# A change to a kernel

A Trainium2 kernel in raw Bass. Each change is traced through the code before it is run; then its result is given, and at the end why.

## The inputs

From the reference program:

~~~python
kernel_name = 'mk_recurrent_d2_jaxref_r4_bf0de0'
~~~

The reference program's inputs, by name, type and shape:

~~~text
L0_attn_x: float32 [4, 2048, 256]
L0_attn_Wqkv: float32 [768, 256]
L0_attn_Wout: float32 [256, 256]
L0_ffn_weight_fp8: float32 [256, 256]
L0_ffn_bias: float32 [256]
L0_ffn_input_scale: float32 [1]
L0_ffn_weight_scale: float32 [1]
L1_attn_wq: float32 [256, 256]
L1_attn_bq: float32 [256]
L1_attn_wk: float32 [256, 256]
L1_attn_bk: float32 [256]
L1_attn_wv: float32 [256, 256]
L1_attn_bv: float32 [256]
L1_attn_wo: float32 [256, 256]
L1_attn_bo: float32 [256]
L1_ffn_wg: float32 [256, 8]
L1_ffn_w1: float32 [8, 256, 1024]
L1_ffn_b1: float32 [8, 1024]
L1_ffn_w2: float32 [8, 1024, 256]
L1_ffn_b2: float32 [8, 256]
~~~

## The kernel

This version passes the check below. Parts that the changes do not touch are left out, as marked.

~~~python
from contextlib import ExitStack
import numpy as np
import concourse.bass as bass
from concourse import mybir
ALU = mybir.AluOpType
ACT = mybir.ActivationFunctionType
AX = mybir.AxisListType.X
F32 = mybir.dt.float32
F32R = mybir.dt.float32r
BF16 = mybir.dt.bfloat16
F8 = mybir.dt.float8e4
I32 = mybir.dt.int32
U32 = mybir.dt.uint32
P = 128
B, M, D = 4, 2048, 256
T = B * M
H, HD = 16, 16
SEG, DIL, BLK = 512, 8, 64
NSEG = T // SEG
SPB = M // SEG
# ... lines 21 to 23 left out
TT = SEG // P
NT = T // P
E, TOPK, HID = 8, 2, 1024
CAP = TOPK * ((T + E - 1) // E)
NSLOT = E * CAP
SCALE = HD ** -0.5
# ... lines 30 to 32 left out
G = 4
NG = H // G
# ... lines 35 to 38 left out
PART = 2
HALF = P // 2
PAIRS = G // 2
STACK = 3 * HD
# ... lines 43 to 48 left out
class Events:
    def __init__(self, nc, ctx, prefix, counts, dma, bare=()):
        self.bare = bare
        self.k, self.unit, self.sem = {}, {}, {}
        for name, k in counts.items():
            self.k[name], self.unit[name] = k, 16 if name in dma else 1
            self.sem[name] = ctx.enter_context(nc.semaphore(f"{prefix}_{name}"))
    def start(self, e):
        for name, s in self.sem.items():
            if name not in self.bare:
                e.sem_inc(s, self.unit[name])
    def at(self, name, n, j):
        return (n * self.k[name] + j + (name not in self.bare)) * self.unit[name]
    def wait(self, e, name, n, j):
        e.wait_ge(self.sem[name], self.at(name, n, j))
    def done(self, ins, name):
        return ins.then_inc(self.sem[name], self.unit[name])
class Steps:
    def __init__(self, e, sem, base, ev=None):
        self.e, self.sem, self.base, self.n, self.ev = e, sem, base, 0, ev
        self.last, self.seen = None, {}
    def then(self, ins):
        self.n += 1
        self.last = self.sem, self.base + self.n
        return ins.then_inc(self.sem, 1)
    def mark(self, ins, name, step=None):
        self.seen[name] = self.seen.get(name, 0) + 1
        self.last = self.ev.sem[name], self.ev.at(name, self.at if step is None else step, self.seen[name])
        return self.ev.done(ins, name)
    def step(self, n):
        self.at, self.seen = n, {}
# ... lines 80 to 83 left out
def layers_phase(nc, io, dram):
    with ExitStack() as ctx:
        def sb(name, shape, dt=F32):
            return ctx.enter_context(nc.sbuf_tensor("a_" + name, shape, dt))
        def ps(name, shape, dt=F32):
            return ctx.enter_context(nc.psum_tensor("a_" + name, shape, dt))
        ident = sb("ident", [P, P])
# ... lines 91 to 148 left out
        ob = ps("ob", [P, SEG])
        NP0 = H // 2
        counts = dict(
            var=1, rstd=1, xn=1, tr=1, trc=2, q=1, qc=1, kv=1, kvc=1, ff=2, ffc=2, quant=1, clip=1, round=2, wide=3,
            s=NP0, shift=NP0, wexp=NP0, pv=NP0, oc=4, ot=4, norm=4, ytr=1, ytc=2,
            so=2, sog=2, ez=2, gate=1, x1=1, x1_out=1,
            var1=1, rstd1=1, xn1=1, xn1_out=1, tr1=1, tr1c=2, pj=4, pjc=4, rot=1, rot1=1, p1=1, p2=1,
            qk_out=4 * PART, vj=4, vjc=4, lc=4, v_out=NG, l_out=1)
        counts.update(x_in0=1, x_in1=1)
        ev = Events(nc, ctx, "a", counts, {"x_in0", "x_in1", "x1_out", "xn1_out", "qk_out", "v_out", "l_out"})
# ... lines 159 to 185 left out
        with nc.Block() as block:
            @block.sync
            def _(sp):
                loads = [
                    (ident[:], io["c_ident"]), (headmask[:], io["c_headmask"]),
# ... lines 191 to 205 left out
                def load(b, c, m):
                    src = io["x"][bass.ds(b, 1), c * SEG:(c + 1) * SEG, :]
                    ev.done(sp.dma_start(x[:, c % 2], src.rearrange("o (t p) d -> p (o t) d", p=P)), f"x_in{c % 2}")
# ... lines 209 to 212 left out
                def store_layer1(b, c, n):
# ... lines 214 to 216 left out
                    for i in range(PART):
# ... lines 218 to 223 left out
                    for hg in range(NG):
                        dst = dram["v"][bass.ds(b * NG + hg, 1), c * SEG:(c + 1) * SEG, :]
                        ev.done(sp.dma_start(dst.rearrange("o (t p) w -> p (o t) w", p=P),
                                             v32[:, :, hg * G:(hg + 1) * G, :].rearrange("p t h w -> p t (h w)")),
# ... lines 228 to 230 left out
                def first():
# ... lines 232 to 243 left out
                turns(sp, first, both, lambda: store_layer1(B - 1, SPB - 1, NSEG - 1))
                for name in ("x1_out", "xn1_out", "qk_out", "v_out", "l_out"):
                    sp.wait_ge(ev.sem[name], 16 * (NSEG * counts[name] + 1))
            @block.gpsimd
            def _(pool):
# ... lines 249 to 274 left out
                def first():
# ... lines 276 to 296 left out
                turns(pool, first, both, second)
            @block.tensor
            def _(pe):
                pe.wait_ge(consts, 16 * NCONST)
                pe.wait_ge(ready, 1)
                def turn_tokens(src, name):
                    for k in range(DC):
                        for t in range(TT):
                            last = pe.transpose(tb[:, k, t * P:(t + 1) * P], src[:, t, k * P:(k + 1) * P], ident[:])
# ... lines 306 to 310 left out
                def keys(m):
# ... lines 312 to 317 left out
                    for half in range(2):
                        for k in range(DC):
                            last = pe.matmul(kv[half * KN:(half + 1) * KN, D:2 * D], xnT[:, k, ::DIL],
# ... lines 321 to 338 left out
                def values(m, p):
                    ev.wait(pe, "wexp", m, p + 1)
                    if p % 2 == 0:
                        ev.wait(pe, "oc", m, p // 2)
                    r = (p % 2) * 2 * HW
                    ev.done(pe.matmul(ob[r:r + 2 * HW, :], vbd[:, p, :], wexp[:, p % 2, :], start=True, stop=True), "pv")
                def turn(m, g):
                    ev.wait(pe, "oc", m, g + 1)
                    ev.wait(pe, "norm", m, g)
                    for t in range(TT):
                        last = pe.transpose(kv[:, t * P:(t + 1) * P], oT[:, g % 2, t * P:(t + 1) * P], ident[:])
                    ev.done(last, "ot")
# ... lines 351 to 364 left out
                def project(m):
# ... lines 366 to 369 left out
                    for f in range(2):
# ... lines 371 to 374 left out
                        ev.done(last, "so")
# ... lines 376 to 431 left out
            def _(act):
# ... lines 433 to 437 left out
                def out_copy(m, g):
                    ev.wait(act, "pv", m, 2 * g + 2)
                    ev.wait(act, "ot", m, max(g - 1, 0))
                    ev.done(act.activation(oT[:, g % 2, :], ob[:], ACT.Copy), "oc")
# ... lines 442 to 452 left out
                def part0(n):
# ... lines 454 to 456 left out
                    ev.done(act.activation(part[0][:], rot[:], ACT.Copy), "p1")
# ... lines 458 to 463 left out
                def turn_both(m, n):
# ... lines 465 to 469 left out
                    ev.done(act.activation(square[:], clipped[:], ACT.Square), "wide")
# ... lines 471 to 475 left out
                    ev.done(act.activation(xq[:], coarse[:], ACT.Copy), "wide")
                    ev.wait(act, "round", m, 2)
                    act.sem_inc(passed, 1)
                    ev.done(act.activation(doubled[:], half8[:], ACT.Copy, scale=2.0), "wide")
                    for p in range(NP0):
                        ev.wait(act, "shift", m, p + 1)
                        ev.wait(act, "pv", m, max(p - 1, 0))
                        ev.done(act.activation(wexp[:, p % 2, :], shifted[:, p % 2, :], ACT.Exp, scale=SCALE), "wexp")
# ... lines 484 to 495 left out
                    def half_tanh(f):
# ... lines 497 to 499 left out
                        ev.done(act.activation(ez[:, 2 * f:2 * f + 2], z[:, 2 * f:2 * f + 2], ACT.Tanh, scale=0.5), "ez")
                    half_tanh(0)
                    ev.wait(act, "ytr", m, 1)
                    ev.wait(act, "so", m, 0)
# ... lines 504 to 515 left out
            def _(dve):
# ... lines 517 to 523 left out
                setup.then(dve.tensor_tensor(wf_rest[:], wf[:], wf_piece[0][:], ALU.subtract))
# ... lines 525 to 527 left out
                setup.then(dve.tensor_tensor(wf_piece[2][:], wf_rest[:], wf_piece[1][:], ALU.subtract))
# ... lines 529 to 536 left out
                def find_norm(st, src, i, n, var):
                    for t in range(TT):
                        st.then(dve.bn_stats(stats[:, i, t, :], src[:, t, :]))
# ... lines 540 to 549 left out
                def norm_tokens(st, src, dst, i, n, rs, done):
                    ev.wait(dve, rs, n, 1)
                    for t in range(TT):
                        last = dve.tensor_scalar(dst[:, t, :], src[:, t, :], mv[:, i, t, 0:1],
                                                 rstd[:, i, t:t + 1], ALU.subtract, ALU.mult)
# ... lines 555 to 568 left out
                def quantise_rest(st, m):
                    ev.wait(dve, "wide", m, 3)
# ... lines 571 to 573 left out
                def block_diagonal(st, m):
                    ev.wait(dve, "kv", m, 1)
                    ev.wait(dve, "pv", m, 0)
# ... lines 577 to 583 left out
                def shift(st, m, p):
# ... lines 585 to 587 left out
                    st.then(dve.tensor_reduce(keymax[:, p % 2, :], blocks, AX, ALU.max))
                    st.settle()
                    st.mark(dve.tensor_tensor(
                        shifted[:, p % 2, :].rearrange("p (n q) -> p n q", q=BLK), blocks,
                        keymax[:, p % 2, :].unsqueeze(2).to_broadcast([P, NBLK, BLK]), ALU.subtract), "shift", m)
                def normalise(st, m, g):
                    ev.wait(dve, "ot", m, g + 1)
# ... lines 595 to 601 left out
                    out = y[:, :, g * G * HD:(g + 1) * G * HD].rearrange("p t (h d) -> p t h d", d=HD)
                    st.mark(dve.tensor_tensor(
                        out, turned[:, :, :, 0:HD], rden[:].unsqueeze(3).to_broadcast([P, TT, G, HD]), ALU.mult),
                        "norm", m)
                def residual(st, c, m, n, ahead):
# ... lines 607 to 616 left out
                    if ahead:
                        normed_tokens(st, m + 1, *ahead, 1)
# ... lines 619 to 624 left out
                    for f in range(2):
                        ev.wait(dve, "so", m, f + 1)
# ... lines 627 to 632 left out
                def rotate(st, n, c):
                    cos, sin = rotary(c)
                    ev.wait(dve, "pjc", n, 4)
                    ev.wait(dve, "p1", n, 0)
# ... lines 637 to 639 left out
                    st.mark(dve.tensor_tensor(rot[:, :, 0, :], rot[:, :, 0, :], prod[:], ALU.subtract), "rot", n)
                def rest(st, n):
                    ev.wait(dve, "p1", n, 1)
                    st.mark(dve.tensor_tensor(part[1][:], rot[:], part[0][:].bitcast(F32), ALU.subtract), "p2", n)
# ... lines 644 to 658 left out
                def turn_both(st, m, c1, n, c, ahead):
# ... lines 660 to 668 left out
                    for p in range(NP0):
# ... lines 670 to 679 left out
                        if ahead and p == NORM_AT:
                            normed_tokens(st, m + 1, *ahead, 0)
                    residual(st, c1, m, n, ahead)
                def first():
# ... lines 684 to 687 left out
                    assert st.n == FIRST_STEPS, ("first", st.n)
                def both(b, c):
                    n = b * SPB + c
                    st = Steps(dve, dve_step, FIRST_STEPS + n * TURN_STEPS, ev)
                    st.last = ev.sem["x1"], ev.at("x1", n, 1)
# ... lines 693 to 697 left out
                def second():
                    n = NSEG - 1
                    st = Steps(dve, dve_step, FIRST_STEPS + n * TURN_STEPS - NORM_STEPS, ev)
                    st.last = ev.sem["x1"], ev.at("x1", n, 1)
# ... lines 702 to 709 left out
                turns(dve, first, both, second)
class Route:
    def __init__(self, nc, ctx, io, dram, keep, inside, totals):
        def sb(name, shape, dt=F32):
            return ctx.enter_context(nc.sbuf_tensor("r_" + name, shape, dt))
        def sem(name):
            return ctx.enter_context(nc.semaphore("r_" + name))
        KT = TOPK * NT
        before = sb("before", [P, P], BF16)
# ... lines 719 to 726 left out
        best = sb("best", [P, TOPK, NT])
# ... lines 728 to 739 left out
        loads, zeroed, shifted, weights, hots, prefix, step = map(
            sem, ("loads", "zeroed", "shifted", "weights", "hots", "prefix", "step"))
        table_zero = sem("table_zero")
        placed = sem("placed")
# ... lines 744 to 762 left out
        def weigh(act):
            act.wait_ge(shifted, 1)
            act.activation(score[:], logit[:], ACT.Exp).then_inc(weights, 1)
# ... lines 766 to 768 left out
        def choose(dve):
# ... lines 770 to 773 left out
            wide = lambda a: a.unsqueeze(2).to_broadcast([P, NT, E])
# ... lines 775 to 778 left out
            then(dve.tensor_reduce(total[:], logit[:], AX, ALU.max))
            dve.tensor_tensor(logit[:], logit[:], wide(total[:]), ALU.subtract).then_inc(shifted, 1)
            dve.wait_ge(weights, 1)
            then(dve.tensor_reduce(total[:], score[:], AX, ALU.add))
            then(dve.reciprocal(total[:], total[:]))
            then(dve.tensor_tensor(score[:], score[:], wide(total[:]), ALU.mult))
            for k in range(TOPK):
                s = score if k == 0 else rest
                then(dve.tensor_reduce(best[:, k], s[:], AX, ALU.max))
                then(dve.tensor_tensor(below[:], s[:], wide(best[:, k]), ALU.is_lt))
                then(dve.scalar_tensor_tensor(out=below[:], in0=below[:], scalar=float(2 * E), in1=ids,
                                              op0=ALU.mult, op1=ALU.add))
                then(dve.tensor_reduce(which[:, k], below[:], AX, ALU.min))
                then(dve.tensor_tensor(hot[:, k], ids, wide(which[:, k]), ALU.is_equal))
# ... lines 793 to 796 left out
            then(dve.tensor_tensor(total[:], best[:, 0], best[:, 1], ALU.add))
            then(dve.reciprocal(total[:], total[:]))
            for k in range(TOPK):
                then(dve.tensor_tensor(gate[:, k], best[:, k], total[:], ALU.mult))
        def find_places(dve):
# ... lines 802 to 810 left out
            then(dve.tensor_tensor(running[:], running[:], count[:], ALU.subtract))
# ... lines 812 to 814 left out
            then(dve.tensor_reduce(loc[:], place[:], AX, ALU.add))
# ... lines 816 to 818 left out
                                          op0=ALU.mult, op1=ALU.add))
            then(dve.tensor_copy(flat(keep["slot"]), slotf[:]))
            then(dve.tensor_tensor(flat(gate), flat(gate), valid[:], ALU.mult))
            then(dve.tensor_tensor(destf[:], slotf[:], flat(spill), ALU.subtract))
            then(dve.tensor_tensor(destf[:], destf[:], valid[:], ALU.mult))
            then(dve.tensor_tensor(destf[:], destf[:], flat(spill), ALU.add))
            dve.tensor_copy(flat(keep["dest"]), destf[:]).then_inc(placed, 1)
        self.load, self.zero_table, self.wait_placed, self.prefix_sums, self.weigh = (
            load, zero_table, wait_placed, prefix_sums, weigh)
        self.choose, self.find_places = choose, find_places
def attend_phase(nc, io, dram, keep):
    with ExitStack() as ctx:
        def sb(name, shape, dt=F32):
# ... lines 832 to 838 stand in the diff
        key_mask = sb("key_mask", [P, 2, P], BF16)
        query_mask = sb("query_mask", [P, 2, P], BF16)
        qs = sb("qs", [P, NBUF, PAIRS, M], F32R)
        ks = sb("ks", [P, NBUF, PAIRS, M], F32R)
        vs = sb("vs", [P, NBUF, NQT, G * HW])
        ex = sb("ex", [P, NE, SEG])
        best = sb("best", [P, QROWS, SPB])
        negmax = sb("negmax", [P, P])
        mT = sb("mT", [QROWS, PART, P], F32R)
        osb = sb("osb", [P, SEG])
        rden = sb("rden", [P, TT, G])
# ... lines 850 to 858 stand in the diff
        for qc in range(SPB):
            first = TT * qc
            for j in range(first):
                steps.append((qc, [(j, 0, SEG)]))
            steps.append((qc, [(first, 0, SEG)]))
# ... lines 864 to 870 stand in the diff
            return [("c", ahead, qc, p, qt, ch) for qt in range(TT * qc, TT * qc + TT)
                    for ch in range(qc + 1) for p in range(PAIRS)]
        def stream(quarters, turned):
            out = []
            for (ahead, qc), t in zip(quarters, turned):
                chunks = quarter(ahead, qc)
                out += chunks[:2] + ([("t",) + t] if t else []) + chunks[2:]
            return out
        lead = stream([(0, 0), (0, 1), (0, 2)], [None, (0, 0), (0, 1)])
        run = stream([(0, 3), (1, 0), (1, 1), (1, 2)], [(0, 2), (0, 3), (1, 0), (1, 1)])
        tail = stream([(0, 3)], [(0, 2)]) + [("t", 0, 3)]
        LEAD, RUN = len(lead), len(run)
        def wide(item):
            return min(SEG, (item[4] + 1) * P - item[5] * SEG) if item[0] == "c" else P // 2
        FIXED = P // 2
        step_work = np.cumsum([0] + [steps[u // 2][1][-1][1] + steps[u // 2][1][-1][2] + FIXED for u in range(2 * NS)])
        item_work = np.cumsum([wide(x) + FIXED for x in run])
        slot_of = [min(u for u in range(2 * NS) if step_work[u + 1] * item_work[-1] >= w * step_work[-1])
                   for w in item_work]
        def due(u, more):
            return [k for k in range(RUN if more else len(tail)) if slot_of[k] == u]
        def closes(items, k):
            return items[k][0] == "c" and not any(x[:3] == items[k][:3] for x in items[k + 1:])
        def turned_at(items, ahead, qc):
            return items.index(("t", ahead, qc)) + 1
        def summed_after(s):
# ... lines 897 to 903 stand in the diff
        NLOAD = 2 * 3 * PAIRS + 2
        ev = Events(nc, ctx, "at", counts, {"m_in", "y_out0", "y_out1"})
        for i in range(NBUF):
            ev.unit[f"in{i}"] = 16 * NLOAD
        consts = ctx.enter_context(nc.semaphore("at_consts"))
        ready = ctx.enter_context(nc.semaphore("at_ready"))
        passed = ctx.enter_context(nc.semaphore("at_passed"))
        setup = ctx.enter_context(nc.semaphore("at_setup"))
        scat_copy = ctx.enter_context(nc.semaphore("at_scat_copy"))
        scattered = ctx.enter_context(nc.semaphore("at_scattered"))
        NCONST = 2 + 4 + NBUF * PAIRS
        LOOPED = (NGROUPS - 2) // NBUF
        def groups(e, body):
            body(0, 0, 0, True, True)
            with e.Fori(0, LOOPED) as i:
                for k in range(NBUF):
                    body(i * NBUF + (1 + k), (1 + k) % NBUF, i + (2 + k) // NBUF, False, True)
            for g in range(1 + LOOPED * NBUF, NGROUPS):
                body(g, g % NBUF, (g + 1) // NBUF, False, g + 1 < NGROUPS)
        with nc.Block() as block:
            @block.sync
            def _(sp):
                route.load(sp)
                for out, in_ in ((ident[:], io["c_ident"]), (identb[:], io["c_identb"])):
                    sp.dma_start(out, in_).then_inc(consts, 16)
                for a in range(2):
                    half = slice(a * HALF, (a + 1) * HALF)
                    sp.dma_start(key_mask[half], io["c_mask_k"].rearrange("(f r) c -> r f c", r=HALF)).then_inc(consts, 16)
                    sp.dma_start(query_mask[half], io["c_mask_q"].rearrange("(f r) c -> r f c", r=HALF)).then_inc(consts, 16)
                sp.wait_ge(ready, 1)
                for a in range(2):
                    at = a * HALF + STACK
                    for i in range(NBUF):
                        sp.dma_start(ks[at:at + PART, i].bitcast(F32), ex[0:PART, 0:PAIRS * M // SEG, :]).then_inc(consts, 16)
                def load(g, r):
                    for m, rows, parts in ((0, qs, Q_PARTS), (1, ks, K_PARTS)):
                        for a in range(2):
                            for s, i in enumerate(parts):
                                at = a * HALF + s * HD
                                heads = dram["qk"][m, i].rearrange("(g p a) f j t -> g p a (f j) t", p=PAIRS, a=2)
                                src = heads[g, :, a].rearrange("o p r t -> r (o p) t")
                                sp.dma_start(rows[at:at + HD, r].bitcast(F32), src).then_inc(ev.sem[f"in{r}"], 16)
                    for f in range(2):
                        src = dram["v"][g, f * (M // 2):(f + 1) * (M // 2), :].rearrange("o (t p) w -> p (o t) w", p=P)
                        sp.dma_start(vs[:, r, f * (NQT // 2):(f + 1) * (NQT // 2)], src).then_inc(ev.sem[f"in{r}"], 16)
                def maxima(r, qc, it, done):
                    ev.wait(sp, "mx", it, done)
                    for i in range(PART):
                        for a in range(2):
                            at = a * HALF + STACK + i
                            for p in range(PAIRS):
                                row = qc * TT * G + (a * PAIRS + p) * TT
                                ev.done(sp.dma_start(qs[at:at + 1, r, p, qc * SEG:(qc + 1) * SEG].bitcast(F32),
                                                     mT[row:row + TT, i, :].bitcast(F32)), "m_in")
                def output(g, qc):
                    ev.wait(sp, "norm", g, qc + 1)
                    dst = dram["y"][bass.ds(g, 1), qc * SEG:(qc + 1) * SEG, :]
# ... lines 961 to 967 stand in the diff
                        if not isinstance(g, int) or g + 2 < NGROUPS:
                            ev.wait(sp, "pv", g, 0)
                            sp.sem_inc(passed, 1)
                            load(bass.ds(g + 2, 1), (r + 2) % NBUF)
# ... lines 972 to 988 stand in the diff
                    sp.wait_ge(ev.sem[f"y_out{k}"], 16 * (NGROUPS * SPB // 2 + 1))
            @block.gpsimd
            def _(pool):
                pool.wait_ge(ready, 1)
                route.wait_placed(pool)
                def scatter(i):
                    pool.tensor_copy(idx[:], keep["dest"][:, :, bass.ds(i, 1)].rearrange("p k o -> p (k o)")).then_inc(scat_copy, 1)
                    pool.tensor_copy(tok[:, 0:1], keep["token"][:, bass.ds(i, 1)]).then_inc(scat_copy, 1)
                    pool.wait_ge(scat_copy, 2 * i + 2)
                    pool.sem_inc(passed, 1)
                    for k in range(TOPK):
                        pool.indirect_dma_start(
                            out=dram["table"], out_offset=bass.IndirectOffsetOnAxis(ap=idx[:, k:k + 1], axis=0),
                            in_=tok[:, 0:1], in_offset=None).then_inc(scattered, 16)
                scatter(0)
                with pool.Fori(1, NT) as i:
                    pool.wait_ge(scattered, 16 * TOPK * i)
                    pool.sem_inc(passed, 1)
                    scatter(i)
                pool.wait_ge(scattered, 16 * TOPK * NT)
            @block.tensor
            def _(pe):
                pe.wait_ge(consts, 16 * NCONST)
                pe.wait_ge(ready, 1)
                def add_mask(out, mask, a, half, last):
# ... lines 1014 to 1068 stand in the diff
                        for h in range(G):
                            last = pe.matmul(ob[h * HW:(h + 1) * HW, SEG - w:SEG], vs[:, r, kt, h * HW:(h + 1) * HW],
                                             ex[:, (G * s + h) % NE, at:at + w], start=(kt == 0),
                                             stop=(s in ends and kt == tiles[-1][0]), skip_group_check=True)
                    ev.done(last, "pv")
                def turn(g, qc):
                    ev.wait(pe, "oc", g, qc + 1)
                    for t in range(TT):
                        last = pe.transpose(ob[:, t * P:(t + 1) * P], osb[:, t * P:(t + 1) * P], ident[:])
                    ev.done(last, "ot")
                def group(g, r, use, first, more):
                    items = run if more else tail
                    for s in range(NS):
                        if s in starts:
                            ev.wait(pe, "m_in", g, G * PART * (steps[s][0] + 1))
                        for p in range(PAIRS):
                            key_scores(g, r, s, p, first)
                            for k in due(2 * s + p, more):
                                stream_item(g, r, use, g, LEAD, items, k)
                        if s - 2 in ends:
                            turn(g, ends.index(s - 2))
                        if not first and s == 1:
                            turn(g - 1, SPB - 1)
                        if not first and s == 0:
                            values(g - 1, (r - 1) % NBUF, NS - 1)
# ... lines 1094 to 1097 left out
                for k in range(LEAD):
                    stream_item(0, 0, 0, 0, 0, lead, k)
                groups(pe, group)
                values(NGROUPS - 1, (NGROUPS - 1) % NBUF, NS - 1)
                turn(NGROUPS - 1, SPB - 1)
            @block.scalar
            def _(act):
                act.wait_ge(ready, 1)
                route.weigh(act)
                def out_copy(g, qc):
                    ev.wait(act, "pv", g, ends[qc] + 1)
                    ev.done(act.activation(osb[:], ob, ACT.Copy), "oc")
                def group(g, r, use, first, more):
                    for s in range(NS):
# ... lines 1112 to 1124 stand in the diff
            @block.vector
            def _(dve):
                ev.start(dve)
                dve.memset(ex[0:PART, 0:PAIRS * M // SEG, :], 1.0).then_inc(setup, 1)
                dve.memset(negmax[:], 0.0).then_inc(setup, 1)
                dve.memset(best[:], LOWEST).then_inc(setup, 1)
                dve.wait_ge(setup, 3)
# ... lines 1132 to 1154 stand in the diff
                    ev.wait(dve, f"y_out{qc % 2}", g, qc // 2)
                    ev.done(dve.reciprocal(rden[:], turned[:, :, :, HD]), "rden")
                    ev.wait(dve, "rden", g, qc + 1)
                    out = yout[:, qc % 2].rearrange("p t (h d) -> p t h d", d=HD)
                    ev.done(dve.tensor_tensor(out, turned[:, :, :, 0:HD], rden[:].unsqueeze(3).to_broadcast([P, TT, G, HD]),
                                              ALU.mult), "norm")
                def group(g, r, use, first, more):
                    items = run if more else tail
                    for s in range(NS):
                        for p in range(PAIRS):
                            for k in due(2 * s + p, more):
                                stream_item(g, g, LEAD, items, k)
                        if s - 2 in ends:
                            normalise(g, ends.index(s - 2))
                        if not first and s == 1:
                            normalise(g - 1, SPB - 1)
                route.choose(dve)
                for k in range(LEAD):
                    stream_item(0, 0, 0, lead, k)
# ... lines 1174 to 1177 left out
def experts_phase(nc, io, dram):
    with ExitStack() as ctx:
        def sb(name, shape, dt=F32):
            return ctx.enter_context(nc.sbuf_tensor("e_" + name, shape, dt))
        def ps(name, shape, dt=F32):
            return ctx.enter_context(nc.psum_tensor("e_" + name, shape, dt))
        HC = HID // P
        NCH = CAP // SEG
        NH = 4
        ident = sb("ident", [P, P])
# ... lines 1188 to 1205 left out
        tb = ps("tb", [P, DC, SEG])
        hb = ps("hb", [P, NH, SEG])
        ob = ps("ob", [P, 2, SEG])
        TURN = 2 * NCH
        NTURN = E // 2
        counts = dict(tr=1, xh=DC, xl=DC, h=HC, hh=HC, hraw=HC, hl=HC, o=TT, oc=TT)
        ev = Events(nc, ctx, "e", counts, set())
        pev = Events(nc, ctx, "ew", dict(w0=2, w1=2, t0=1, t1=1, g0=TT, g1=TT, out0=1, out1=1),
                     {"w0", "w1", "t0", "t1", "g0", "g1", "out0", "out1"}, {"g0", "g1"})
        xev = Events(nc, ctx, "ex", dict(now=2, wh=2, wl=2), set())
# ... lines 1216 to 1222 left out
        def at(i, u):
            return bass.ds(2 * i + u, 1)
        with nc.Block() as block:
            @block.sync
            def _(sp):
                for out, in_ in ((ident[:], io["c_ident"]), (b1[:], io["b1T"]), (b2[:], io["b2"].partition_broadcast(P))):
                    sp.dma_start(out, in_).then_inc(consts, 16)
                sp.wait_ge(ready, 1)
                def load(i, u):
                    pev.done(sp.dma_start(table[:, u], dram["table"][bass.ds((2 * i + u) * CAP, CAP), :].rearrange("(p c) o -> p (c o)", p=P)), f"t{u}")
                    pev.done(sp.dma_start(w1[:, u], io["w1"][at(i, u)].rearrange("o (k p) h -> p (o k) h", p=P)), f"w{u}")
                    pev.done(sp.dma_start(w2[:, u], io["w2"][at(i, u)].rearrange("o (k p) d -> p (o k) d", p=P)), f"w{u}")
                for u in range(2):
                    load(0, u)
                def turn(i, more):
                    for u in range(2):
                        for q in range(NCH):
                            n = i * TURN + u * NCH + q
                            ev.wait(sp, "oc", n, TT)
                            sp.sem_inc(passed, 1)
                            rows = dram["eo"][bass.ds((2 * i + u) * CAP, CAP), :].rearrange("(p c) d -> p c d", p=P)
                            pev.done(sp.dma_start(rows[:, q * TT:(q + 1) * TT, :], og[:, q % 2]), f"out{q % 2}")
# ... lines 1245 to 1247 left out
                for k in range(2):
                    sp.wait_ge(pev.sem[f"out{k}"], 16 * (E * NCH // 2 + 1))
            @block.gpsimd
            def _(pool):
                pool.wait_ge(ready, 1)
                with pool.Fori(0, NTURN) as i:
                    for u in range(2):
                        pev.wait(pool, f"t{u}", i, 1)
                        for q in range(NCH):
# ... lines 1257 to 1259 left out
                            for t in range(TT):
# ... lines 1261 to 1264 left out
                                ).then_inc(pev.sem[f"g{q % 2}"], 16)
            @block.tensor
            def _(pe):
                pe.wait_ge(consts, 48)
                pe.wait_ge(ready, 1)
                def turn_tokens(i, c):
# ... lines 1271 to 1273 left out
                    for k in range(DC):
                        for t in range(TT):
                            last = pe.transpose(tb[:, k, t * P:(t + 1) * P], xg[:, c % 2, t, k * P:(k + 1) * P], ident[:])
# ... lines 1277 to 1283 left out
                def turn(i, more):
                    for c in range(TURN):
# ... lines 1286 to 1301 left out
                        for t in range(TT):
                            ev.wait(pe, "oc", n, max(t - 1, 0))
                            rows = slice(t * P, (t + 1) * P)
                            for m in range(HC):
                                if t == 0:
                                    ev.wait(pe, "hl", n, m + 1)
                                out = ob[:, t % 2, 0:D]
                                high, low = hh[:, c % 2, m, rows], hl[:, c % 2, m, rows]
# ... lines 1310 to 1316 left out
            def _(act):
# ... lines 1318 to 1324 left out
                def split_weights(i, u):
                    pev.wait(act, f"w{u}", i, 2)
                    for dst, src in ((w1h, w1), (w2h, w2)):
                        xev.done(act.activation(dst[:, u], src[:, u], ACT.Copy), "wh")
# ... lines 1329 to 1349 left out
            def _(dve):
# ... lines 1351 to 1354 left out
                def split_tokens(n):
                    for k in range(DC):
                        ev.wait(dve, "xh", n, k + 1)
                        ev.done(dve.tensor_tensor(xl[:, k, :], tb[:, k, :], xh[:, k, :].bitcast(F32), ALU.subtract), "xl")
                def split_weights(i, u):
                    for j, (high, low, w) in enumerate(((w1h, w1l, w1), (w2h, w2l, w2))):
                        xev.wait(dve, "wh", 2 * i + u, j + 1)
                        xev.done(dve.tensor_tensor(low[:, u], w[:, u], high[:, u].bitcast(F32), ALU.subtract), "wl")
                def turn(i, more):
                    for c in range(TURN):
                        n = i * TURN + c
                        u = c // NCH
                        if c % NCH == 0:
                            ev.wait(dve, "hh", n, 0)
                            dve.sem_inc(passed, 1)
                            xev.done(dve.tensor_copy(b1now[:, u:u + 1], b1[:, at(i, u)]), "now")
                            xev.done(dve.tensor_copy(b2now[:, u:u + 1], b2[:, at(i, u)]), "now")
                            xev.wait(dve, "now", 2 * i + u, 2)
                        for m in range(HC):
# ... lines 1374 to 1378 left out
                            ev.done(dve.tensor_tensor(hl[:, c % 2, m, :], h[:, m % 2], hh[:, c % 2, m, :].bitcast(F32),
                                                      ALU.subtract), "hl")
# ... lines 1381 to 1386 left out
                        for t in range(TT):
# ... lines 1388 to 1390 left out
                            ev.done(dve.tensor_tensor(og[:, c % 2, t, :], ob[:, t % 2, 0:D], b2now[:, u], ALU.add), "oc")
# ... lines 1392 to 1394 left out
def combine_phase(nc, io, dram, keep, out):
    with ExitStack() as ctx:
        def sb(name, shape, dt=F32):
            return ctx.enter_context(nc.sbuf_tensor("f_" + name, shape, dt))
        def ps(name, shape, dt=F32):
            return ctx.enter_context(nc.psum_tensor("f_" + name, shape, dt))
        ident = sb("ident", [P, P])
        wo = sb("wo", [P, DC, D])
        bo = sb("bo", [P, D])
        y = sb("y", [P, 2, TT, NG, G * HD])
# ... lines 1405 to 1407 left out
        rows = sb("rows", [P, SPB, TOPK, TT, D])
# ... lines 1409 to 1413 left out
        tb = ps("tb", [P, DC, SEG])
        sc = ps("sc", [P, 2, SEG])
        inputs = {f"{a}{k}": c for a, c in (("in", NG + 1), ("out", 1)) for k in range(2)}
        ev = Events(nc, ctx, "f", dict(tr=1, trc=DC, so=2, sb=2, z=1, th=1, res=1), set())
        par = Events(nc, ctx, "fp", inputs, set(inputs))
        gathers = {f"rows{c}": TOPK * TT for c in range(SPB)}
        bev = Events(nc, ctx, "fb", dict(gate=1, **gathers), set(gathers), set(gathers))
# ... lines 1421 to 1427 left out
        with nc.Block() as block:
            @block.sync
            def _(sp):
                for dst, src in ((ident[:], io["c_ident"]), (wo[:], io["wo1T"].rearrange("(k p) n -> p k n", p=P)),
                                 (bo[:], io["bo1"].partition_broadcast(P))):
                    sp.dma_start(dst, src).then_inc(consts, 16)
                sp.wait_ge(ready, 1)
                def load(b, c):
                    k = c % 2
                    for hg in range(NG):
                        src = dram["y"][bass.ds(b * NG + hg, 1), c * SEG:(c + 1) * SEG, :]
                        par.done(sp.dma_start(y[:, k, :, hg, :], src.rearrange("o (t p) d -> p (o t) d", p=P)), f"in{k}")
# ... lines 1440 to 1455 left out
                for k in range(2):
                    sp.wait_ge(par.sem[f"out{k}"], 16 * (NSEG // 2 + 1))
            @block.gpsimd
            def _(pool):
                pool.wait_ge(ready, 1)
                def gather(b, again):
                    if again:
                        bev.wait(pool, f"rows{SPB - 1}", b, 0)
# ... lines 1464 to 1466 left out
                    for c in range(SPB):
# ... lines 1468 to 1471 left out
                        for k in range(TOPK):
                            for t in range(TT):
                                at = c * TT + t
                                pool.indirect_dma_start(
                                    out=rows[:, c, k, t, :], out_offset=None, in_=dram["eo"],
                                    in_offset=bass.IndirectOffsetOnAxis(ap=slot[:, k, at:at + 1], axis=0)
                                ).then_inc(bev.sem[f"rows{c}"], 16)
# ... lines 1479 to 1482 left out
            def _(pe):
                pe.wait_ge(consts, 48)
                pe.wait_ge(ready, 1)
                with pe.Fori(0, B) as b:
                    for c in range(SPB):
# ... lines 1488 to 1491 left out
                        for k in range(DC):
                            for t in range(TT):
                                last = pe.transpose(tb[:, k, t * P:(t + 1) * P], ysrc[:, t, k * P:(k + 1) * P], ident[:])
# ... lines 1495 to 1497 left out
                        for f in range(2):
# ... lines 1499 to 1502 left out
                            ev.done(last, "so")
            @block.scalar
            def _(act):
                act.wait_ge(ready, 1)
                with act.Fori(0, B) as b:
                    for c in range(SPB):
                        n = b * SPB + c
                        ev.wait(act, "tr", n, 1)
                        ev.wait(act, "so", n, 0)
# ... lines 1512 to 1515 left out
                        ev.done(act.activation(th[:], z[:], ACT.Tanh, scale=0.5), "th")
            @block.vector
            def _(dve):
# ... lines 1519 to 1523 left out
                with dve.Fori(0, B) as b:
                    st = Steps(dve, dve_step, b * DVE_STEPS, ev)
                    st.last = ev.sem["res"], ev.at("res", b * SPB, 0)
                    for c in range(SPB):
# ... lines 1528 to 1530 left out
                        bev.wait(dve, f"rows{c}", b, TOPK * TT)
# ... lines 1532 to 1538 left out
                        for t in range(TT):
                            st.then(dve.tensor_scalar(s[:, t], rows[:, c, 1, t], gate[:, 1, c * TT + t:c * TT + t + 1], None, ALU.mult))
                        st.settle()
                        for t in range(TT):
                            last = dve.scalar_tensor_tensor(out=z[:, t], in0=rows[:, c, 0, t], scalar=gate[:, 0, c * TT + t:c * TT + t + 1],
# ... lines 1544 to 1546 left out
                        for f in range(2):
                            ev.wait(dve, "so", n, f + 1)
# ... lines 1549 to 1560 left out
def build(nc, io, out):
    with ExitStack() as ctx:
        dram = {name: nc.dram_tensor("s_" + name, shape, dt, kind="Internal").ap() for name, shape, dt in SCRATCH}
# ... lines 1564 to 1570 left out
SCRATCH = [
    ("x1", (T, D), F32), ("xn1", (T, D), F32), ("qk", (2, PART, B * H, 2, HD // 2, M), F32),
    ("v", (NGROUPS, M, G * HW), F32), ("logits", (P, NT, E), F32), ("table", (NSLOT + TOPK * T, 1), I32),
    ("y", (NGROUPS, M, G * HD), F32), ("eo", (NSLOT, D), F32),
# ... lines 1575 to 1611 left out
def kernel(**inputs):
# ... lines 1613 to 1616 left out
    io = {name: nc.dram_tensor(name, a.shape, mybir.dt.from_np(a.dtype), kind="ExternalInput").ap()
          for name, a in arrays.items()}
# ... lines 1619 to 1622 left out
~~~

## The check

Each version is built for the chip and then run in the instruction-level simulator with its race detector on. The run must end, and the outputs must be finite and agree with the reference within bounds. A version can fail by a data race, a semaphore race, a deadlock, NaN or inf, wrong values, a read of memory that it has not written, or a refusal by the build. The simulator fills memory that was never written with NaN and refuses most reads of bytes that still belong to an earlier tile.

## Change 1, to the kernel above

~~~diff
--- before.py
+++ after.py
@@ -832,7 +832,7 @@
             return ctx.enter_context(nc.sbuf_tensor("at_" + name, shape, dt))
         def ps(name, shape, dt=F32):
             return ctx.enter_context(nc.psum_tensor("at_" + name, shape, dt))
-        NBUF, NE, NST, NP1 = 3, 4 * G, 3, 2
+        NBUF, NE, NST, NP1 = 3, 4 * G, 2 * PAIRS, 3
         QROWS = G * NQT
         ident = sb("ident", [P, P])
         identb = sb("identb", [P, P], BF16)
@@ -850,9 +850,9 @@
         yout = sb("yout", [P, 2, TT, G * HD])
         idx = sb("idx", [P, 2], I32)
         tok = sb("tok", [P, 2], I32)
-        p1 = ps("p1", [P, NP1, PAIRS, SEG])
-        so = ps("so", [P, NST + 1, SEG])
-        ob = so[:, NST, :]
+        p1 = ps("p1", [P, NP1, SEG])
+        so = ps("so", [P, NST, SEG])
+        ob = ps("ob", [P, SEG])[:]
         route = Route(nc, ctx, io, dram, keep, so[:, 0:2, :].rearrange("p a q -> p (a q)"),
                       so[:, 2:4, :].rearrange("p a q -> p (a q)"))
         steps = []
@@ -864,7 +864,7 @@
             steps.append((qc, [(first + 1, 0, SEG - P), (first + 3, SEG - P, P)]))
             steps.append((qc, [(first + 2, 0, SEG - 2 * P)]))
         NS = len(steps)
-        NV = NS * G
+        NV = NS * PAIRS
         ends = [max(s for s in range(NS) if steps[s][0] == qc) for qc in range(SPB)]
         starts = [0] + [s + 1 for s in ends[:-1]]
         def quarter(ahead, qc):
@@ -897,7 +897,7 @@
             return s + 2 if s in starts else s + 1
         def sums_after(s):
             return [x for x in range(NS) if summed_after(x) == s]
-        counts = dict(s1=RUN, mx=RUN, neg=SPB, mstep=SPB, m_in=G * PART * SPB, st=NV, ex=NV, pv=NS, oc=SPB, ot=SPB,
+        counts = dict(s1=2 * RUN, mx=2 * RUN, neg=SPB, mstep=SPB, m_in=G * PART * SPB, st=NV, ex=NV, pv=NS, oc=SPB, ot=SPB,
                       norm=SPB, y_out0=SPB // 2, y_out1=SPB // 2, rden=SPB)
         for i in range(NBUF):
             counts[f"in{i}"] = 1
@@ -961,7 +961,7 @@
                     ev.done(sp.dma_start(dst.rearrange("o (t p) d -> p (o t) d", p=P), yout[:, qc % 2]), f"y_out{qc % 2}")
                 def group(g, r, use, first, more):
                     items = run if more else tail
-                    maxima(r, 2, g, LEAD + turned_at(items, 0, 2))
+                    maxima(r, 2, g, 2 * LEAD + 2 * turned_at(items, 0, 2))
                     if first:
                         load(slice(2, 3), 2)
                     else:
@@ -972,17 +972,17 @@
                         output(g - 1, 3)
                     output(g, 0)
                     output(g, 1)
-                    maxima(r, 3, g, LEAD + turned_at(items, 0, 3))
+                    maxima(r, 3, g, 2 * LEAD + 2 * turned_at(items, 0, 3))
                     if more:
-                        maxima((r + 1) % NBUF, 0, g, LEAD + turned_at(items, 1, 0))
+                        maxima((r + 1) % NBUF, 0, g, 2 * LEAD + 2 * turned_at(items, 1, 0))
                     output(g, 2)
                     if more:
-                        maxima((r + 1) % NBUF, 1, g, LEAD + turned_at(items, 1, 1))
+                        maxima((r + 1) % NBUF, 1, g, 2 * LEAD + 2 * turned_at(items, 1, 1))
                 load(slice(0, 1), 0)
                 load(slice(1, 2), 1)
                 route.zero_table(sp)
                 for qc in range(2):
-                    maxima(0, qc, 0, turned_at(lead, 0, qc))
+                    maxima(0, qc, 0, 2 * turned_at(lead, 0, qc))
                 groups(sp, group)
                 output(NGROUPS - 1, 3)
                 for k in range(2):
@@ -1014,55 +1014,56 @@
                     rows = slice(a * HALF, (a + 1) * HALF)
                     return pe.matmul(out[:, half * HALF:(half + 1) * HALF], mask[rows, half, :], identb[rows, rows],
                                      start=False, stop=last)
-                def row_scores(r, item, b):
+                def row_scores(r, item, banks):
                     _, _, qc, p, qt, ch = item
                     w = wide(item)
                     diag = ch == qc
                     for a in range(2):
                         rows = slice(a * HALF, a * HALF + STACK)
-                        last = pe.matmul(p1[:, b, a, 0:w], qs[rows, r, p, qt * P:(qt + 1) * P],
+                        last = pe.matmul(p1[:, banks[a], 0:w], qs[rows, r, p, qt * P:(qt + 1) * P],
                                          ks[rows, r, p, ch * SEG:ch * SEG + w], start=True, stop=not diag)
+                        if not diag:
+                            ev.done(last, "s1")
                     if diag:
                         for half in range(2):
                             for a in range(2):
-                                last = add_mask(p1[:, b, a, w - P:w], key_mask, a, half, half == 1)
-                    return last
+                                last = add_mask(p1[:, banks[a], w - P:w], key_mask, a, half, half == 1)
+                                if half == 1:
+                                    ev.done(last, "s1")
                 def stream_item(g, r, use, it, n, items, k):
                     item = items[k]
-                    if n + k >= NP1:
-                        ev.wait(pe, "mx", it, n + k - NP1 + 1)
+                    at = 2 * (n + k)
+                    if at + 2 > NP1:
+                        ev.wait(pe, "mx", it, at + 2 - NP1)
                     if item[0] == "c":
                         if item[1] == 1 and item[1:] == quarter(1, 0)[0][1:]:
                             ev.wait(pe, f"in{(r + 1) % NBUF}", use, 1)
-                        last = row_scores((r + item[1]) % NBUF, item, (n + k) % NP1)
+                        row_scores((r + item[1]) % NBUF, item, (at % NP1, (at + 1) % NP1))
                     else:
                         ev.wait(pe, "neg", g + item[1], item[2] + 1)
-                        last = pe.transpose(p1[:, (n + k) % NP1, 0, 0:P], negmax[:], ident[:])
-                    ev.done(last, "s1")
+                        pe.transpose(p1[:, at % NP1, 0:P], negmax[:], ident[:]).then_inc(ev.sem["s1"], 2)
                 def key_scores(g, r, s, p, first):
                     qc, tiles = steps[s]
-                    v = G * s + 2 * p
+                    v = PAIRS * s + p
+                    b = 2 * (v % PAIRS)
                     for i, (kt, at, w) in enumerate(tiles):
                         diag = kt >= TT * qc
                         q0 = (qc + 1) * SEG - w
                         done = i == len(tiles) - 1
                         for a in range(2):
-                            if i == 0 and (not first or v + a >= NST):
-                                ev.wait(pe, "ex", g, v + a - NST + 1)
+                            if i == 0 and a == 0 and (not first or v >= PAIRS):
+                                ev.wait(pe, "ex", g, v - PAIRS + 1)
                             rows = slice(a * HALF, a * HALF + ROWS)
-                            last = pe.matmul(so[:, (v + a) % NST, at:at + w], ks[rows, r, p, kt * P:(kt + 1) * P],
+                            last = pe.matmul(so[:, b + a, at:at + w], ks[rows, r, p, kt * P:(kt + 1) * P],
                                              qs[rows, r, p, q0:q0 + w], start=True, stop=not diag)
-                            if done and not diag:
-                                ev.done(last, "st")
                         if diag:
                             for half in range(2):
                                 for a in range(2):
-                                    last = add_mask(so[:, (v + a) % NST, at:at + P], query_mask, a, half, half == 1)
-                                    if done and half == 1:
-                                        ev.done(last, "st")
+                                    last = add_mask(so[:, b + a, at:at + P], query_mask, a, half, half == 1)
+                    ev.done(last, "st")
                 def values(g, r, s):
                     qc, tiles = steps[s]
-                    ev.wait(pe, "ex", g, G * s + G)
+                    ev.wait(pe, "ex", g, PAIRS * s + PAIRS)
                     if s in starts:
                         ev.wait(pe, "norm", g, qc)
                     for kt, at, w in tiles:
@@ -1112,13 +1113,14 @@
                         width = steps[s][1][-1][1] + steps[s][1][-1][2]
                         if not first or s >= NE // G:
                             ev.wait(act, "pv", g, s - NE // G + 1)
-                        for h in range(G):
-                            v = G * s + h
+                        for p in range(PAIRS):
+                            v = PAIRS * s + p
                             ev.wait(act, "st", g, v + 1)
-                            ev.done(act.activation(ex[:, v % NE, 0:width], so[:, v % NST, 0:width], ACT.Exp, scale=SCALE), "ex")
-                            if h == 0 and s - 2 in ends:
+                            to, b = 2 * v % NE, 2 * (v % PAIRS)
+                            ev.done(act.activation(ex[:, to:to + 2, 0:width], so[:, b:b + 2, 0:width], ACT.Exp, scale=SCALE), "ex")
+                            if p == 0 and s - 2 in ends:
                                 out_copy(g, ends.index(s - 2))
-                            if h == 0 and s == 1 and not first:
+                            if p == 0 and s == 1 and not first:
                                 out_copy(g - 1, SPB - 1)
                 groups(act, group)
                 out_copy(NGROUPS - 1, SPB - 1)
@@ -1132,23 +1134,26 @@
                 dve.sem_inc(ready, 1)
                 def stream_item(g, it, n, items, k):
                     item = items[k]
-                    ev.wait(dve, "s1", it, n + k + 1)
+                    at = 2 * (n + k)
                     if item[0] == "c":
                         _, ahead, qc, p, qt, ch = item
-                        at = qc * TT * G + p * TT + qt % TT
-                        ev.done(dve.tensor_reduce(best[:, at:at + TT * PAIRS + 1:TT * PAIRS, ch], p1[:, (n + k) % NP1, :, 0:wide(item)],
-                                                  AX, ALU.max), "mx")
+                        for a in range(2):
+                            row = qc * TT * G + (a * PAIRS + p) * TT + qt % TT
+                            ev.wait(dve, "s1", it, at + a + 1)
+                            ev.done(dve.tensor_reduce(best[:, row:row + 1, ch], p1[:, (at + a) % NP1, 0:wide(item)],
+                                                      AX, ALU.max), "mx")
                         if closes(items, k):
-                            ev.wait(dve, "mx", it, n + k + 1)
+                            ev.wait(dve, "mx", it, at + 2)
                             rows = slice(qc * TT * G, (qc + 1) * TT * G)
                             ev.done(dve.tensor_reduce(negmax[:, rows], best[:, rows, 0:qc + 1], AX, ALU.max, negate=True), "neg")
                     else:
                         _, ahead, qc = item
-                        src = p1[0:QROWS, (n + k) % NP1, 0, 0:P]
+                        src = p1[0:QROWS, at % NP1, 0:P]
+                        ev.wait(dve, "s1", it, at + 2)
                         ev.wait(dve, "m_in", g + ahead, G * PART * qc)
                         ev.done(dve.tensor_copy(mT[:, 0], src), "mstep")
                         ev.wait(dve, "mstep", g + ahead, qc + 1)
-                        ev.done(dve.tensor_tensor(mT[:, 1], src, mT[:, 0].bitcast(F32), ALU.subtract), "mx")
+                        dve.tensor_tensor(mT[:, 1], src, mT[:, 0].bitcast(F32), ALU.subtract).then_inc(ev.sem["mx"], 2)
                 def normalise(g, qc):
                     ev.wait(dve, "ot", g, qc + 1)
                     turned = ob.rearrange("p (t h w) -> p t h w", t=TT, w=HW)
~~~

### Trace

1. Hunks in order.
 - Constants: NST 3→4, NP1 2→3, with NP1 now counting single banks.
 - PSUM: `p1` becomes three banks, `so` four, `ob` a tensor of its own.
 - `NV` becomes NS*PAIRS; the counts of `s1` and `mx` double.
 - SP: every `maxima` threshold doubles.
 - PE: `row_scores`, `stream_item` and `key_scores` get new banks, waits and increments; `values` waits on `ex` in pairs.
 - ACT: one Exp covers two banks of `so` and two slots of `ex`.
 - DVE: a chunk is reduced by two instructions; the transposed item increments `mx` by 2.

2. PSUM space. Before: p1 2*2 banks + so 4 = 8. After: 3 + 4 + 1 = 8 banks of 2 KiB, exactly 16 KiB per partition. Each slice of 512 fp32 is one bank. `ob` is `ps(...)[:]`, an access pattern as before, so `ob[h * HW:...]`, `ob.rearrange` and the bare `ob` in `out_copy` keep working.

3. Route's scratch. It takes `so[:, 0:2]` and `so[:, 2:4]`; both still exist. Bank 3 used to be `ob` and is now written by `key_scores` at v=1, a=1. Could that overtake a DVE read in `find_places`? In the first group the old code wrote banks 0, 1 and 2 with no `ex` wait, two of them holding `inside` and one holding `totals`. The new code writes 0, 1, 2, 3 in that PE order. The calls of `prefix_sums` and `find_places` are in left-out lines, so the ordering itself cannot be read. Bank 3 is written later than bank 0 on PE, so an ordering placed in front of bank 0's first write also covers bank 3.

4. The p1 ring on PE. `at = 2 * (n + k)`; wait `mx` ≥ at-1 if at+2 > 3.
 - Item 0: at=0, banks 0, 1, no wait.
 - Item 1: at=2, banks 2, 0, waits for 1; the previous user of bank 0 is sequence 0, whose reduce makes mx 1.
 - Item 2: at=4, banks 1, 2, waits for 3; bank 1 belonged to sequence 1, bank 2 to sequence 2, and mx 3 covers 0..2.
 - In general the newest former user is sequence at-2, covered by count at-1.
 While sequence at-1 is still being read, its bank (at-1)%3 differs from at%3 and (at+1)%3. No bank is shared by PE and DVE.

5. Transposed items. They use bank at%3 and skip the second number. PE increments `s1` by 2, and DVE waits `s1` at at+2, then increments `mx` by 2 on the last read. The next item waits for at+1, first met at at+2. Is an increment of 2 on a compute instruction legal? The Trainium skill's overview states that compute semaphores step by 1; its DMA page describes larger DMA increments only. The printed `then_inc(self.sem[name], self.unit[name])` passes an integer, and 16 is used with it, but on DMAs. This remains a residual risk of refusal, with no printed builder check behind it.

6. s1 in a diagonal item. The order is score a0, score a1, mask half 0 a0, a1, then half 1 a0 (done), half 1 a1 (done). The first increment follows all three matmuls into banks[0]; matmuls complete in program order. DVE waits at+1 and reads banks[0] while PE may still write banks[1]: different banks. Off the diagonal each score matmul increments once. Both cases add 2. Within one item row tile a writes only banks[a], so the two row tiles do not meet in one bank there.

7. Group arithmetic. `at("mx", g, j)` = g*2*RUN + j + 1. Group 0 starts at 2*LEAD after the lead, and group g at g*2*RUN + 2*LEAD. RUN = 32+8+16+24 chunks + 4 transposes = 84, so 168 per group. SP waits 2*LEAD + 2*(index+1), met exactly by the transposed item's increment. The lead form is 2*(index+1). Both agree.

8. DVE rows. Old: at = qc*16 + p*4 + qt%4, second element 8 further. New: (a*2+p)*4 gives a*8 + p*4. Same rows. Output [P,1] for an input [P,w] reduced over X. `closes` waits for mx at+2, after both reduces, before `negmax` is made. PE still waits `neg` before transposing.

9. key_scores. v=2s+p, b=2p. Wait ex ≥ v-1: v=2 waits for ex count 1, the Exp of v=0, which read banks 0, 1. A middle one, s=10, p=1: v=21 waits for 20 Exps, covering v=19. Last: s=35, p=1, v=71 waits for 70. Next group v=0: count g*72-1, which covers old v=70, the last user of banks 0, 1. Good. Only a==0 of tile 0 waits, and that wait covers both banks. The `st` increment stands outside the tile loop, once per pair; it is on the last a=1 matmul, and in-order completion covers a=0.

10. Two-tile steps: tile 0 writes columns 0:384, tile 1 writes 384:512 with start=True, which clears bits of the bank but no data; tile 0's sums and masks are already complete. Width 512 is fully written.

11. ACT. `to = 2*v % 16`: s=0 gives 0, 2; s=3 gives 12, 14; s=4 gives 0, 2 again. `values` reads (4s+h)%16 with h=2p+a: the same slot as b+a. Slot reuse waits pv for s-3, i.e. step s-4 done. One activation over two banks is allowed; the skill's advanced page says trn2 reads several PSUM banks in one instruction. No PE write touches the pair, since PE waits for its `ex`.

12. Deadlock over out_copy. ACT at step s runs p0's Exp, then waits pv of s-2 before p1. PE at s issues both key_scores first: p1 needs only ex of (s-1, p1), already past. Values of s-2 must be issued before that; the call is in left-out lines, but it is not altered. `turn` then waits `oc`. No cycle.

13. Deadlock over the shorter ring. PE item k now needs DVE's first half of item k-1. DVE's `t(1,0)` (item 44) waits for m_in of quarter 3, which SP sends after `output(g, 1)`, needing norm 2, done at s=11. Item 44 is past half of 84 items, so its slot lies well after s=11. `t(1,1)` needs only maxima(next, 0). The next group's `t(0,2)` needs output(g, 2), normalised at s=22. PE item k-1 is always issued before k, and DVE meets it in the same or an earlier slot, before the normalise that needs PE's turn. No cycle.

14. Weighing. Every ring, count and slot index agrees. Two things stay open: the builder's view of an increment of 2, and the unseen ordering of Route's reads. The riskiest new access is PE's write of p1 bank (at+1)%3, closed by `ev.wait(pe, "mx", it, at + 2 - NP1)`. The forecast is that it passes.

Verdict before the run: it passes the check (chance of passing: 84 in 100).

### Result

The version passed the check. It also gave the right result on a Trainium2 chip.

## Why change 1 passed

A near version failed with a data race:

~~~text
PsumBankConflict: PSUM bank conflict (core 0): PE WRITE(at_p1) and the earlier DVE READ(at_p1) both use PSUM bank 2, partitions 0-31, and nothing orders them: the earlier instruction is DVE instruction #1393 and engine PE is only synchronized with DVE instructions through #1392.
Prior Instruction I-16387 : DVE TensorTensor wait:S[at_mx]>=22 out=[dt.float32r@at_mT_set+128:[[256, 64], [1, 128]]] in=[dt.float32@at_p1_set+1024:[[1536, 64], [1, 128]], dt.float32@at_mT_set:[[256, 64], [1, 128]]] op=AluOpType.subtract  update:S[at_mx]++1
[cut]
~~~

From that version to this one:

~~~diff
--- before.py
+++ after.py
@@ -898,5 +898,5 @@
         def sums_after(s):
             return [x for x in range(NS) if summed_after(x) == s]
-        counts = dict(s1=2 * RUN, mx=2 * RUN, neg=SPB, m_in=G * PART * SPB, st=NV, ex=NV, pv=NS, oc=SPB, ot=SPB,
+        counts = dict(s1=2 * RUN, mx=2 * RUN, neg=SPB, mstep=SPB, m_in=G * PART * SPB, st=NV, ex=NV, pv=NS, oc=SPB, ot=SPB,
                       norm=SPB, y_out0=SPB // 2, y_out1=SPB // 2, rden=SPB)
         for i in range(NBUF):
@@ -1042,5 +1042,5 @@
                     else:
                         ev.wait(pe, "neg", g + item[1], item[2] + 1)
-                        ev.done(pe.transpose(p1[:, at % NP1, 0:P], negmax[:], ident[:]), "s1")
+                        pe.transpose(p1[:, at % NP1, 0:P], negmax[:], ident[:]).then_inc(ev.sem["s1"], 2)
                 def key_scores(g, r, s, p, first):
                     qc, tiles = steps[s]
@@ -1150,9 +1150,9 @@
                         _, ahead, qc = item
                         src = p1[0:QROWS, at % NP1, 0:P]
-                        ev.wait(dve, "s1", it, at + 1)
+                        ev.wait(dve, "s1", it, at + 2)
                         ev.wait(dve, "m_in", g + ahead, G * PART * qc)
-                        ev.done(dve.tensor_copy(mT[:, 0], src), "mx")
-                        ev.wait(dve, "mx", it, at + 1)
-                        ev.done(dve.tensor_tensor(mT[:, 1], src, mT[:, 0].bitcast(F32), ALU.subtract), "mx")
+                        ev.done(dve.tensor_copy(mT[:, 0], src), "mstep")
+                        ev.wait(dve, "mstep", g + ahead, qc + 1)
+                        dve.tensor_tensor(mT[:, 1], src, mT[:, 0].bitcast(F32), ALU.subtract).then_inc(ev.sem["mx"], 2)
                 def normalise(g, qc):
                     ev.wait(dve, "ot", g, qc + 1)
~~~

The riskiest place is the transposed item in the three-bank `p1` ring: it fills one bank but consumes two sequence numbers, and DVE reads that bank twice. The passing version puts the copy on `mstep` and raises `mx` only on the second read, with `then_inc(ev.sem["mx"], 2)`. PE's next item is held by `ev.wait(pe, "mx", it, at + 2 - NP1)`.

The near run shows what this prevents. The first transposed item in `lead` has index 10 (8 chunks, then 2), so `at` is 20 and the bank is 20 % 3 = 2. Item 11 has `at` 22, uses banks 1 and 2, and waits for `mx` count 21, semaphore value 22 with the starting increment. In the near version `tensor_copy` already raised `mx` from 21 to 22. That freed PE while the subtract, itself waiting for 22, still read bank 2. The message matches: `S[at_mx]>=22`, bank 2, PE synchronized through #1392 and not #1393. The printed part names no PE instruction; item 11 is likely. In the passing version `mx` goes from 21 to 23 when the subtract completes.

The ring arithmetic comes from the code. That two engines must not meet in one bank and quadrant comes from the message and the PSUM skill page.

The near version's `s1` also rose by only 1 for an item that takes two numbers; a later hang from that is likely, not run.

The trace in hindsight. Steps 4 and 5 decided it: the wait covers sequence `at`-2, and the transposed item raises `mx` by 2 on its last read, so the wait is "first met at at+2". Step 5 is thin: it does not mention `mstep`, the semaphore that orders the copy before the subtract without touching `mx`.

Recounted and right: RUN 84, transposed item 44, NS 36, and the norms at s=11 and s=22. The result settles step 5's doubt about an increment of 2, which the build accepts and the chip run bore out. Step 3 rested on left-out calls of `prefix_sums` and `find_places`, and step 12 on the left-out `values` call; the pass showed no fault in either.

To carry over. When a ring's semaphore counts single banks and one item takes two numbers for one bank that is read twice, check that no increment before the last read can meet the producer's wait for that bank.
